# A change to a kernel

A Trainium2 kernel in raw Bass. Each change is traced through the code before it is run; then its result is given, and at the end why.

## The inputs

From the reference program:

~~~python
kernel_name = 'mk_flamingo_gated_d4_seqx_r4_1551c4'
~~~

The reference program's inputs, by name, type and shape:

~~~text
x: float32 [2, 1024, 256]
ctx_1024: float32 [2, 77, 256]
mask_BxS2_bf1: bool [2, 77]
g_xattn: float32 [4]
g_ffn: float32 [4]
L0_xattn_fm_w: float32 [16, 16]
L0_xattn_fm_b: float32 [16]
L0_xattn_fc_w: float32 [256, 512]
L0_xattn_fc_b: float32 [256]
L0_ffn_wg_red: float32 [16, 256]
L0_ffn_wg: float32 [8, 16]
L0_ffn_w1: float32 [8, 256, 1024]
L0_ffn_b1: float32 [8, 1024]
L0_ffn_w2: float32 [8, 1024, 256]
L0_ffn_b2: float32 [8, 256]
L1_xattn_W_lin: float32 [512, 256]
L1_xattn_b_lin: float32 [256]
L1_xattn_W_gate: float32 [512, 256]
L1_xattn_b_gate: float32 [256]
L1_ffn_gate_w: float32 [8, 256]
L1_ffn_w_gate: float32 [8, 256, 352]
L1_ffn_w_up: float32 [8, 256, 352]
L1_ffn_w_down: float32 [8, 352, 256]
L1_ffn_sw_gate: float32 [256, 352]
L1_ffn_sw_up: float32 [256, 352]
L1_ffn_sw_down: float32 [352, 256]
L1_ffn_shared_gate_w: float32 [1, 256]
L2_xattn_WQ: float32 [16, 256, 64]
L2_xattn_WK: float32 [16, 256, 64]
L2_xattn_WV: float32 [16, 256, 64]
L2_xattn_WO: float32 [1024, 256]
L2_ffn_w1: float32 [1024, 256]
L2_ffn_conv_w: float32 [1024, 1, 3]
L2_ffn_conv_b: float32 [1024]
L2_ffn_w2: float32 [256, 1024]
L3_xattn_g_x: float32 [256]
L3_xattn_b_x: float32 [256]
L3_xattn_g_l: float32 [256]
L3_xattn_b_l: float32 [256]
L3_xattn_Wq: float32 [256, 1024]
L3_xattn_Wkv: float32 [256, 2048]
L3_xattn_Wout: float32 [1024, 256]
L3_xattn_g_o: float32 [256]
L3_xattn_b_o: float32 [256]
L3_ffn_cn_w1: float32 [256, 256]
L3_ffn_cn_b1: float32 [256]
L3_ffn_cn_w2: float32 [256, 128]
L3_ffn_cn_b2: float32 [128]
L3_ffn_cn_w3: float32 [128, 64]
L3_ffn_cn_b3: float32 [64]
L3_ffn_cn_w4: float32 [64, 1]
L3_ffn_cn_b4: float32 [1]
L3_ffn_gc_w1: float32 [256, 128]
L3_ffn_gc_b1: float32 [128]
L3_ffn_gc_w2: float32 [128, 64]
L3_ffn_gc_b2: float32 [64]
L3_ffn_gc_w3: float32 [64, 1]
L3_ffn_gc_b3: float32 [1]
L3_ffn_adaptive_range: float32 [1]
~~~

## The kernel

This version passes the check below. Parts that the changes do not touch are left out, as marked.

~~~python
from contextlib import ExitStack
import numpy as np
import concourse.bass as bass
from concourse import mybir
F32 = mybir.dt.float32
BF16 = mybir.dt.bfloat16
U8 = mybir.dt.uint8
U32 = mybir.dt.uint32
ALU = mybir.AluOpType
ACT = mybir.ActivationFunctionType
AX = mybir.AxisListType
P = 128
B, S, D = 2, 1024, 256
T = B * S
NT = T // P
# ... lines 16 to 18 left out
C = 77
H = 16
HC = H * C
NG = 4
GC = HC // NG
# ... lines 24 to 36 left out
DH = 64
# ... lines 38 to 44 left out
def build(nc, A, out, stages=ALL_STAGES):
    ctx = ExitStack()
    with ctx:
        def sb(name, shape, dt=F32):
            return ctx.enter_context(nc.sbuf_tensor(name, shape, dt))
        def sem(name):
            return ctx.enter_context(nc.semaphore(name))
        X = sb("x_res", [P, NT, D])
# ... lines 53 to 68 left out
        WE = sb("w_even", [P, 9216])
        WO = sb("w_odd", [P, 8192])
        AR = sb("arena", [P, 16384])
        small = sb("small", [P, 640])
        zero = sb("zero_row", [P, DX])
        OT = sb("out_feat", [P, 4, S])
        PS = ctx.enter_context(nc.psum_tensor("ps", [P, 8, 512], F32))
        def cut(region, at, *shape, rows=P, dt=F32):
            n = int(np.prod(shape))
            words = n if dt == F32 else n // 2
            v = region[0:rows, at:at + words]
            if dt != F32:
                v = v.bitcast(dt)
            if len(shape) == 2:
                v = v.rearrange("p (a b) -> p a b", a=shape[0])
            if len(shape) == 3:
                v = v.rearrange("p (a b c) -> p a b c", a=shape[0], b=shape[1])
            return v
        s0_bd = cut(WE, 0, 2, P)
        s0_fct = cut(WE, 256, NG, D)
        s0_kf = cut(WE, 1280, NG, B * C)
        s0_fcb = cut(WE, 1896, D)
        s0_sgr = cut(WE, 2152, P)
# ... lines 92 to 98 stand in the diff
        s4_wk = cut(WE, 0, KD, H * DH)
        s4_wv = cut(WE, 2048, KD, H * DH)
        s4_wqt = cut(WE, 4096, 8, D)
        s4_wo = cut(WE, 6144, 8, D)
        s4_caus = cut(WE, 8192, GC)
        s4_mk = cut(AR, 0, B, KD, HC)
        s4_vo = cut(AR, 4928, B, NF, D)
# ... lines 106 to 111 stand in the diff
        rt_lg = cut(AR, 8288, T, rows=16)
        GW = 15776
        s1_wgr = cut(AR, GW, KD, 16)
        s1_wg = cut(AR, GW + 32, 16, rows=E0)
        s1_wgsq = cut(AR, GW + 48, 16, rows=E0)
        s1_wgn = cut(AR, GW + 64, 4, rows=E0)
        s1_wgu = cut(AR, GW + 68, 16, rows=E0)
        s1_wgt = cut(AR, GW + 84, E0, rows=16)
        s1_wrt = cut(AR, GW + 92, KD, P, rows=16)
        s1_gw = cut(AR, GW + 348, KD, E0)
        same_e = cut(AR, GW + 364, 8)
# ... lines 123 to 149 left out
        row_no = cut(small, 140, 1)
# ... lines 151 to 161 left out
        s2_n, s2_eps, s2_r = cut(small, 128, B, 4), cut(small, 136, 1), cut(small, 96, NT)
# ... lines 163 to 175 left out
        s5_cw = cut(small, 256, HID2 // P, 4)
        s5_n = cut(small, 288, 16)
        s5_nb, s5_mg = cut(small, 544, NT), cut(small, 560, 1)
        s5_am, s5_sc, s5_is = cut(small, 304, NT), cut(small, 320, NT), cut(small, 336, NT)
        s5_m2, s5_c2, s5_o2 = cut(small, 352, NT), cut(small, 368, NT), cut(small, 384, NT)
# ... lines 181 to 192 left out
        s6_rb = [cut(AR, 14080 + 256 * i, 4, DH) for i in range(2)]
        s6_z = [cut(AR, 14592 + 512 * i, 2, D) for i in range(2)]
        s6_cnt = cut(AR, 15616, KD, B * C)
        s6_mb = small[:, 568:568 + 40].bitcast(U8)[:, 0:B * C].rearrange("p (b c) -> p b c", b=B)
        s6_cn = cut(AR, 0, B, D, rows=C)
        s6_ot = [cut(xnf, S * c, S) for c in range(4)] + [OT[:, c, :] for c in range(4)]
        s6_gb = cut(small, 400, 4, KD)
        s6_cm, s6_nm = cut(small, 420, 2, 2), cut(small, 424, 2, 2)
        s6_sm, s6_rc = cut(small, 428, 2, 4), cut(small, 436, 2, 4)
# ... lines 202 to 223 left out
        s7_mean = cut(small, 512, KD, B)
        s7_gh1 = cut(small, 520, B)
        s7_gh2 = cut(small, 524, B)
        s7_gf = cut(small, 528, B)
        s7_cb = cut(small, 532, B)
        s7_ar6 = cut(small, 536, 3)
# ... lines 230 to 235 left out
        fct_in = sem("fct_in")
        stage_end = sem("stage_end")
        memset_done = sem("memset_done")
        dve_chain = sem("dve_chain")
        act_chain = sem("act_chain")
        wa_in = {s: sem(f"wa{s}_in") for s in (1, 3)}
        w_in = [sem(f"w{s}_in") for s in range(8)]
        ln_var, ln_std, ln_xn = sem("ln_var"), sem("ln_std"), sem("ln_xn")
        ln_tr, ln_fa, ln_fv = sem("ln_tr"), sem("ln_fa"), sem("ln_fv")
        prep_mm, prep_sb = sem("prep_mm"), sem("prep_sb")
# ... lines 246 to 251 stand in the diff
        dn_mm, dn_add = sem("dn_mm"), sem("dn_add")
        op0_sb, gv_sb = sem("op0_sb"), sem("gv_sb")
        lg_mm, lg_sa, lg_sv, lg_tr, sg3 = sem("lg_mm"), sem("lg_sa"), sem("lg_sv"), sem("lg_tr"), sem("sg3")
        tot_sb, row_pos = sem("tot_sb"), sem("row_pos")
        x2_ss, x2_x, x2_n = sem("x2_ss"), sem("x2_x"), sem("x2_n")
        x2_d = sem("x2_d")
        gv_ss, gv_n = sem("gv_ss"), sem("gv_n")
        rt_e, rt_x = sem("rt_e"), sem("rt_x")
        tanh_done = sem("tanh_done")
        x2_mm, x2_act, x2_dve = sem("x2_mm"), sem("x2_act"), sem("x2_dve")
# ... lines 262 to 276 left out
        s1n = SLOTS[1] if 1 in stages else 0
# ... lines 278 to 294 left out
        ends = {s: i + 1 for i, s in enumerate(stages)}
# ... lines 296 to 300 left out
        for s in stages:
            ln_no[s] = n
            n += 1 if s != 6 else 2
        half_no = {s: i for i, s in enumerate(x for x in stages if x != 5)}
        xn_no, m = {}, 0
        for s in stages:
# ... lines 307 to 309 left out
        for s in stages:
            tr_no[s] = n
            n += 0 if s == 5 else 1
        at_no = {s: i for i, s in enumerate(x for x in stages if x in (0, 4))}
        gt_no = {s: i for i, s in enumerate(x for x in stages if x in (1, 3))}
# ... lines 315 to 319 left out
        up_base = {1: 0, 3: E0 * NB if 1 in stages else 0}
        dn_base = {1: 0, 3: NT if 1 in stages else 0}
# ... lines 322 to 362 left out
        def _(sp):
# ... lines 364 to 380 left out
            def before(s):
                i = stages.index(s)
                if i >= 2:
                    sp.wait_ge(stage_end, 4 * (i - 1))
            def now(s):
                i = stages.index(s)
                if i >= 1:
                    sp.wait_ge(stage_end, 4 * i)
            def vo_trip0():
                for b in range(B):
                    sp.wait_ge(vo_sb, 6 + 8 * b)
                    if b == 0:
                        sp.wait_ge(op0_sb, 2)
# ... lines 394 to 398 left out
                    if b == 1:
                        sp.wait_ge(vo_in, 32)
                    flat = vo_dram[0, b].rearrange("h c d -> (h c) d")
                    sp.dma_start(s0_vo[:, b, 0:NF - 1], flat[0:(NF - 1) * P].rearrange("(f p) d -> p f d", p=P)).then_inc(vo_in, 16)
                    sp.dma_start(s0_vo[0:FL, b, NF - 1], flat[(NF - 1) * P:HC]).then_inc(vo_in, 16)
            def vo_trip(s):
                VO = s4_vo
                a = at_no[s]
# ... lines 407 to 415 left out
                for b in range(B):
                    flat = vo_dram[a, b].rearrange("h c d -> (h c) d")
                    sp.dma_start(VO[:, b, 0:NF - 1], flat[0:(NF - 1) * P].rearrange("(f p) d -> p f d", p=P)).then_inc(vo_in, 16)
                    sp.dma_start(VO[0:FL, b, NF - 1], flat[(NF - 1) * P:HC]).then_inc(vo_in, 16)
            def expert_tiles(st):
# ... lines 421 to 428 left out
                for i in range(SLOTS[st]):
# ... lines 430 to 434 left out
                    elif st == 3 and i == nb - 1:
# ... lines 436 to 467 left out
            for s in stages:
# ... lines 469 to 471 left out
                elif s == 1:
# ... lines 473 to 478 left out
                elif s == 2:
# ... lines 480 to 482 left out
                elif s == 3:
# ... lines 484 to 497 left out
                elif s == 4:
                    token_rows(3)
                    vo_trip(4)
                elif s == 5:
# ... lines 502 to 504 left out
                elif s == 6:
# ... lines 506 to 512 left out
                elif s == 7:
# ... lines 514 to 525 left out
        def _(pe):
            def mm(o, lhsT, rhs, start=True, stop=True, **kw):
                return pe.matmul(o, lhsT, rhs, start=start, stop=stop, **kw)
# ... lines 529 to 541 left out
            def router(st):
# ... lines 543 to 553 left out
                def logits(g):
# ... lines 555 to 558 left out
                    elif g == 0:
# ... lines 560 to 568 left out
                        last.then_inc(lg_tr, 1)
                turn(0)
                turn(1)
                logits(0)
                turn(2)
                logits(1)
                turn(3)
                logits(2)
                back(0)
                logits(3)
                back(1)
# ... lines 580 to 587 stand in the diff
                if s == 4:
                    vo_copied(pe, B * H - 2)
# ... lines 590 to 598 stand in the diff
                        u = t - 2
                        pe.wait_ge(at_p, t0 + u + 1)
                        if u >= 1:
                            pe.wait_ge(at_pta, t0 + u)
                            pe.wait_ge(at_ptv, t0 + u)
                        for f in range(NF):
                            rows = P if f < NF - 1 else FL
                            last = pe.transpose(PS[0:rows, 4 + f // 4, (f % 4) * P:(f % 4 + 1) * P],
                                                pr[:, u % 3, f * P:f * P + rows], ident[:, :])
                        last.then_inc(at_tr, 1)
# ... lines 609 to 615 stand in the diff
                            pe.wait_ge(vo_in, 64)
                        pe.wait_ge(at_pta, t0 + u + 1)
                        pe.wait_ge(at_ptv, t0 + u + 1)
                        if s == 4 and u == 4:
                            pe.wait_ge(q5_n, 1)
                            mm(PS[:, 7, D:D + 2], ones[:, :], s5_n[:, 0:2]).then_inc(q5_s, 1)
                        for f in range(NF):
                            rows = P if f < NF - 1 else FL
                            last = mm(PS[:, 7, 0:D], pt[0:rows, u % 2, f * P:(f + 1) * P], VO[0:rows, u // 8, f], start=(f == 0), stop=(f == NF - 1))
                        last.then_inc(at_o, 1)
            def stage0():
                pe.wait_ge(op0_sb, 1)
                for g in range(NG):
                    mm(PS[:, 4 + g, 0:B * C], s0_bd[:, g % 2], CT[:, g // 2, :]).then_inc(prep_mm, 1)
                def rows_turn(g):
# ... lines 631 to 636 left out
                    elif g == 1:
                        pe.wait_ge(op0_sb, 2)
# ... lines 639 to 645 left out
                def features(n):
                    tb, g = divmod(n, NG)
                    if n < 4:
                        pe.wait_ge(vo_sb, 3 + n)
                    elif n < 8:
# ... lines 651 to 655 left out
                        pe.wait_ge(ln_fv, tb + 1)
                    mm(PS[:, 4 + n % 4, :], s0_bd[:, g % 2], XNT[:, g // 2, tb * 512:(tb + 1) * 512]).then_inc(prep_mm, 1)
                def values(u, bank, c0):
                    b, h = divmod(u, H)
                    g, j = divmod(h, 4)
                    mm(PS[0:C, bank, c0:c0 + D], s0_kf[32 * j:32 * j + 32, g, b * C:(b + 1) * C], s0_fct[32 * j:32 * j + 32, g]).then_inc(vo_mm, 1)
                def fill(t):
                    if t == 0:
                        rows_turn(3)
                    if t < 3:
                        for n in range(4 * t + 4, 4 * t + 8):
# ... lines 667 to 673 stand in the diff
                    if t == NT + 2:
                        pe.wait_ge(gv_sb, 1)
                        pe.transpose(PS[0:16, 1, 0:E0], s1_wgu, ident[0:E0, 0:E0]).then_inc(gt_mm, 1)
                    if t == 2:
                        for u in range(16, 32):
                            i = (u - 16) % 4
                            if u < 20:
                                pe.wait_ge(prep_sb, 17 + i)
                            elif u >= 24:
                                pe.wait_ge(vo_sb, 7 + i)
                            values(u, 4 + i, D * ((u - 16) // 4 % 2))
                        pe.wait_ge(vo_sb, 14)
# ... lines 686 to 688 left out
                    values(u, u % 8, D * (u // 8))
                pe.wait_ge(const_in, 16 * 4)
                rows_turn(0)
                for n in range(4):
                    features(n)
                rows_turn(1)
                rows_turn(2)
                pe.wait_ge(op0_sb, 3)
                def score(t):
                    if t == 0:
                        pe.wait_ge(ln_fa, 2)
# ... lines 700 to 708 stand in the diff
                    last = mm(PS[:, 2, k * E0:(k + 1) * E0], s1_wrt[:, k], s1_wgt)
                last.then_inc(gt_mm, 1)
            def context4():
                pe.wait_ge(per["md_sb", 3], base["md_sb", 3] + SUB * SLOTS[3])
                pe.wait_ge(w_in[4], 16 * 5)
                for n in range(16):
                    w, c = (s4_wk, s4_wv)[n % 2], n // 2
                    if n >= 8 and n % 2 == 0:
                        pe.wait_ge(prep_sb, KT + (n - 8) // 2 + 1)
                    elif n >= 8:
# ... lines 719 to 724 left out
                for u in range(B * H):
                    h, kc = divmod(u, KD)
                    r = 64 * (h % 2)
                    if u >= 4:
                        pe.wait_ge(prep_sb, mk_no(u - 4))
                    mm(PS[:, u % 4, 0:B * C], s4_wqt[r:r + 64, h // 2, kc * P:(kc + 1) * P], s4_kt[r:r + 64, h // 2]).then_inc(prep_mm, 1)
                    b, h = divmod(u, H)
                    r = 64 * (h % 2)
                    if u >= 4:
                        vo_copied(pe, u - 4)
                    mm(PS[0:C, 4 + u % 4, 0:D], s4_vt[r:r + 64, h // 2, b * C:(b + 1) * C], s4_wo[r:r + 64, h // 2]).then_inc(vo_mm, 1)
                for u in range(B * H - 4, B * H):
                    pe.wait_ge(prep_sb, mk_no(u))
                    vo_copied(pe, u)
# ... lines 739 to 744 stand in the diff
                            last = mm(PS[:, g, 0:GC], XNT[:, k, t * P:(t + 1) * P], s4_mk[:, t // 8, k, g * GC:(g + 1) * GC],
# ... lines 746 to 752 stand in the diff
                sel = selc.rearrange("p t e -> p (t e)")
                mm(PS[:, 6, 0:P], sel, ones[:, :]).then_inc(per["ps_mm", st], 1)
                mm(PS[:, 4, 0:P], up_tri, sel, stop=False)
                pe.wait_ge(tot_sb, gt_no[st] + 1)
                mm(PS[:, 4, 0:P], tot_b, tile_m.rearrange("p t e -> p (t e)"), start=False)
                mm(PS[:, 4, P:P + 8], tot_b, same_e).then_inc(per["ps_mm", st], 1)
            def expert_tiles(st):
                n_up = HID0 // P if st == 1 else 3
                wts = s1_w if st == 1 else s3_w
                def turn(i):
# ... lines 763 to 869 left out
            def stage2():
                layer_norm(2)
                for u in range(4):
                    b, hb = divmod(u, 2)
# ... lines 874 to 888 left out
                for t in range(NT):
                    b, i = divmod(t, 8)
# ... lines 891 to 896 left out
            def stage5():
# ... lines 898 to 904 left out
                def hidden(n):
                    b, m = divmod(n, 8)
                    if n >= 8:
                        pe.wait_ge(h5_y1, n - 1)
                    elif n >= 3:
# ... lines 910 to 925 left out
                for i in range(NT + 3):
                    if i < 8:
                        hidden(8 + i)
                    if i < NT:
                        b, r = divmod(i, 8)
# ... lines 931 to 954 left out
            def stage6():
# ... lines 956 to 963 left out
                def piece(n, j, bank):
                    b, c = divmod(n, 8)
# ... lines 966 to 985 left out
                def scores(u):
                    n, qt = divmod(u, 8)
                    if qt == 0 and n == 0:
                        pe.wait_ge(c6_sb, 8)
                    elif qt == 0:
# ... lines 991 to 1160 left out
            for s in stages:
# ... lines 1162 to 1164 left out
        def _(act):
            chain = [0]
            def link(ins):
                chain[0] += 1
                ins.then_inc(act_chain, 1)
                act.wait_ge(act_chain, chain[0])
# ... lines 1171 to 1178 left out
            def layer_norm(s, gb=None):
                row_scale(ln_no[s])
                act.wait_ge(ln_nb, half_no[s] + 1)
                for g, tiles in enumerate(((8, 9, 10, 11), (12, 13), (14, 15), ())):
                    for t in tiles:
                        act.activation(XN[:, t, :], X[:, t, :], ACT.Identity, bias=ln_bias[:, t:t + 1], scale=lnrs[:, t:t + 1]).then_inc(ln_xa, 1)
                    if s in (1, 3) and g == 2:
                        logits_copy(s, 0)
                    act.wait_ge(ln_tr, 8 * tr_no[s] + 2 * g + 1)
                    dst = XNT[:, 0, g * 512:(g + 1) * 512]
                    if gb is None:
                        act.activation(dst, PS[:, 2 * g, :], ACT.Copy).then_inc(ln_fa, 1)
                    else:
# ... lines 1192 to 1209 stand in the diff
                        u = t - 2
                        act.wait_ge(at_tr, t0 + u + 1)
                        if u >= 2:
                            act.wait_ge(at_o, t0 + u - 1)
                        act.activation(pt[:, u % 2, 0:8 * P], PS[:, 4:6, :].rearrange("p a n -> p (a n)"), ACT.Copy).then_inc(at_pta, 1)
            def stage0():
                for g in range(NG):
                    act.wait_ge(prep_mm, g + 1)
                    act.activation(s0_kf[:, g, :], PS[:, 4 + g, 0:B * C], ACT.Exp, bias=s0_zb).then_inc(prep_sb, 1)
                act.activation(sqrt_cell, sqrt_cell, ACT.Sqrt)
                act.wait_ge(ln_var, 1)
                act.activation(lnsd[:, :], lnve[:, :], ACT.Sqrt).then_inc(ln_std, 1)
                def rows_norm(t):
                    act.activation(XN[:, t, :], X[:, t, :], ACT.Identity, bias=ln_bias[:, t:t + 1], scale=lnrs[:, t:t + 1]).then_inc(ln_xa, 1)
                def features(n):
                    tb, g = divmod(n, NG)
                    act.wait_ge(prep_mm, 4 + n + 1)
                    act.activation(s0_qf[:, g, tb * 512:(tb + 1) * 512], PS[:, 4 + n % 4, :], ACT.Exp, bias=s0_zb).then_inc(prep_sb, 1)
# ... lines 1228 to 1239 left out
                def ahead(t):
                    if t < 3:
                        features(4 * t + 4)
                        features(4 * t + 5)
                def behind(t):
                    if t < 3:
                        features(4 * t + 6)
                        features(4 * t + 7)
                    if t == 2:
                        for v in range(8):
# ... lines 1250 to 1256 stand in the diff
                for n in range(0, 16, 2):
                    act.wait_ge(prep_mm, KT + n + 1)
                    act.activation(s4_kt[:, n // 2], PS[:, n % 8, 0:B * C], ACT.Copy).then_inc(prep_sb, 1)
                for u in range(B * H):
                    h, kc = divmod(u, KD)
                    act.wait_ge(prep_mm, KT + 16 + u + 1)
                    act.activation(s4_mk[:, :, kc, h * C:(h + 1) * C], PS[:, u % 4, 0:B * C].rearrange("p (b c) -> p b c", b=B), ACT.Copy).then_inc(prep_sb, 1)
                    act.wait_ge(vo_mm, B * H + u + 1)
# ... lines 1265 to 1271 stand in the diff
                act.activation(rt[1][:, :, 0:E0], rt[1][:, :, 0:E0], ACT.Exp).then_inc(rt_e, 1)
                act.wait_ge(gt_mm, 4)
                act.activation(s1_rwt.rearrange("p (a n) -> p a n", a=4), PS[0:E0, 0:4, :], ACT.Copy).then_inc(gt_sb, 1)
                M = HID0 // P
                for i in range(SLOTS[1]):
                    q = i % 2
                    w = i % WBUF[1]
                    act.wait_ge(per["w1_in", 1, w], 32 * (i // WBUF[1] + 1))
                    if i >= 2:
                        act.wait_ge(per["md_mm", 1], base["md_mm", 1] + SUB * (i - 1))
                    for m in range(M):
                        act.wait_ge(per["mu_mm", 1], base["mu_mm", 1] + M * i + m + 1)
                        act.activation(s1_h[q][:, m], PS[:, (M * i + m) % 4, 0:TS], ACT.Gelu, bias=s1_bt[w][:, m:m + 1]).then_inc(per["mu_act", 1], 1)
            def stage3():
                layer_norm(3)
                act.wait_ge(rt_x, 1 + (1 if 1 in stages else 0))
                act.activation(rt[1][:, :, 0:E1], rt[1][:, :, 0:E1], ACT.Exp).then_inc(rt_e, 1)
# ... lines 1289 to 1304 left out
            def stage2():
                layer_norm(2)
                def tenth(u):
# ... lines 1308 to 1310 left out
                    act.activation(s2_t[:, u % 2], PS[0:C, u, :], ACT.Copy, scale=0.1).then_inc(x2_act, 1)
                def squares(b):
                    act.wait_ge(x2_dve, 2 * b + 2)
                    return act.activation(s2_sq[:, b], s2_a[:, b], ACT.Square, accum_out=s2_n[0:C, b, 0:1])
# ... lines 1315 to 1324 left out
                act.activation(s2_n[0:C, :, 1], s2_n[0:C, :, 0], ACT.Sqrt, bias=s2_eps[0:C]).then_inc(x2_ss, 1)
                act.wait_ge(x2_n, 1)
                for b in range(B):
                    act.activation(s2_a[:, b], s2_a[:, b], ACT.Exp, scale=s2_n[0:C, b, 3:4]).then_inc(x2_act, 1)
# ... lines 1329 to 1338 left out
            def stage5():
                row_scale(ln_no[5])
                act.wait_ge(q5_b, 1)
                def rows_norm(t):
                    act.activation(XN[:, t, :], X[:, t, :], ACT.Identity, bias=s5_nb[:, t:t + 1], scale=lnrs[:, t:t + 1]).then_inc(ln_xn, 1)
                def rows_round(t):
                    act.wait_ge(q5_b, 2 + t // 4)
                    act.activation(XN[:, t, :], XN[:, t, :], ACT.Identity, bias=s5_mg, scale=s5_sc[:, t:t + 1]).then_inc(q5_f, 1)
# ... lines 1347 to 1349 left out
                def middle_tap(n):
                    act.wait_ge(h5_mm, n + 1)
                    ps = PS[:, h5_pair(n):h5_pair(n) + 2, :].rearrange("p a n -> p (a n)")
                    act.activation(s5_y[n // 8][:, n % 8], ps, ACT.Identity, bias=s5_cw[:, n % 8, 3:4], scale=s5_cw[:, n % 8, 1:2]).then_inc(h5_y0, 1)
# ... lines 1354 to 1375 left out
                for i in range(NT + 3):
                    if i < 8:
                        middle_tap(8 + i)
                    if i < NT:
# ... lines 1380 to 1384 left out
                        act.activation(s5_q2f[i % 2], ps, ACT.Identity, bias=s5_mg, scale=s5_c2[:, i:i + 1]).then_inc(t5_f, 1)
                    if 1 <= i <= NT:
# ... lines 1387 to 1390 left out
                        act.activation(s5_q2[u % 2], s5_q2f[u % 2], ACT.Copy, bias=-MAGIC).then_inc(t5_q2, 1)
# ... lines 1392 to 1399 left out
            def stage6():
# ... lines 1401 to 1406 left out
                for k in range(KD):
                    last = act.activation(s6_cnt[:, k], PS[:, k, 0:B * C], ACT.Identity, bias=s6_gb[:, 1, k:k + 1], scale=s6_gb[:, 0, k:k + 1])
                last.then_inc(cn6_f, 1)
                def piece(n, j, bank):
                    kind, lo, hi = PIECES[j]
                    if kind == "q":
                        return act.activation(s6_q[n % 2][:, lo:hi], PS[:, bank, :], ACT.Copy, scale=DH ** -0.5)
# ... lines 1414 to 1429 left out
                for u in range(NU + 5):
# ... lines 1431 to 1438 left out
                    if u < NU:
# ... lines 1440 to 1442 left out
                        for h in range(2):
                            act.wait_ge(a6_mx, 2 * u + h + 1)
                            act.activation(s6_p[u % 2][h][:, 0:KV], s6_sc[h], ACT.Exp, bias=s6_nm[:, u % 2, h:h + 1],
                                           accum_out=s6_sm[:, g % 2, 2 * (u % 2) + h:2 * (u % 2) + h + 1]).then_inc(a6_p, 1)
# ... lines 1447 to 1457 left out
            def stage7():
                row_scale(ln_no[7])
                act.wait_ge(ln_nb, half_no[7] + 1)
                def rows_norm(t):
                    act.activation(XN[:, t, :], X[:, t, :], ACT.Identity, bias=ln_bias[:, t:t + 1], scale=lnrs[:, t:t + 1]).then_inc(ln_xa, 1)
# ... lines 1463 to 1474 left out
                def layer1(s, i):
# ... lines 1476 to 1478 left out
                    act.activation(s7_h1[:, m, tb * 512:(tb + 1) * 512], PS[:, j % 6, :], ACT.Gelu, bias=s7_b[:, m:m + 1]).then_inc(n7_act, 1)
# ... lines 1480 to 1485 left out
                for s in range(STEPS):
                    more = s + 1 < STEPS
                    for j in range(2):
                        tb = 2 * (s % 2) + j
                        act.wait_ge(n7_mm, n7(2, s, j) + 1)
                        act.activation(s7_h2[:, tb * 512:(tb + 1) * 512], PS[:, n7(2, s, j) % 6, :], ACT.Gelu, bias=s7_b[:, 2:3]).then_inc(n7_act, 1)
                    if s == 0:
                        act.wait_ge(gc7_mm, 1)
                        act.activation(s7_gh1, PS[:, 7, 0:B], ACT.Gelu, bias=s7_b[:, 4:5]).then_inc(gc7, 1)
# ... lines 1495 to 1497 left out
                    act.activation(s7_h3[:, s % 2], PS[:, n7(3, s) % 6, :], ACT.Gelu, bias=s7_b3[:, 3:4]).then_inc(n7_act, 1)
                    if s == 0:
                        act.wait_ge(gc7_mm, 2)
                        act.activation(s7_gh2[0:64], PS[0:64, 7, 8:8 + B], ACT.Gelu, bias=s7_b[0:64, 5:6]).then_inc(gc7, 1)
                    if more:
                        layer1(s + 1, 1)
                    if s == 0:
                        act.wait_ge(gc7_mm, 3)
                        act.activation(s7_gf, PS[:, 7, 16:16 + B], ACT.Sigmoid, bias=s7_b[:, 7:8]).then_inc(gc7, 1)
                    for j in range(2):
                        tb = 2 * (s % 2) + j
                        act.wait_ge(n7_mm, n7(4, s, j) + 1)
                        if s >= 2:
                            act.wait_ge(n7_dve, 2 * (s - 2) + j + 1)
                        act.activation(s7_c[:, tb * 512:(tb + 1) * 512], PS[:, n7(4, s, j) % 6, :], ACT.Sigmoid, bias=s7_b[:, 6:7]).then_inc(n7_act, 1)
                    if more:
                        layer1(s + 1, 2)
                        layer1(s + 1, 3)
            todo = {0: stage0, 1: stage1, 2: stage2, 3: stage3, 4: stage4, 5: stage5, 6: stage6, 7: stage7}
            for s in stages:
                todo[s]()
# ... lines 1519 to 1528 stand in the diff
            pool.tensor_tensor(X[:, :, :], X[:, :, :], s0_fcb.unsqueeze(1).broadcast_to([P, NT, D]), ALU.add).then_inc(x0_b, 1)
            pool.wait_ge(vo_in, 64)
            zeroed = [st for st in (1, 3) if st in stages]
            for st in zeroed:
                n = SLOTS[st] * SUB
                pool.dma_start(xs_dram[st].rearrange("(p a) d -> p a d", p=P), zero[:, :].unsqueeze(1).broadcast_to([P, n, DX])).then_inc(zero_out, 16)
            def expert_tiles(st):
                top = 1 if st == 1 else 2
                pool.wait_ge(zero_out, 16 * len(zeroed))
                for j in range(top):
# ... lines 1539 to 1550 left out
            for s in stages:
# ... lines 1552 to 1561 left out
        def _(dve):
            chain = [0]
            def link(ins):
                chain[0] += 1
                ins.then_inc(dve_chain, 1)
                dve.wait_ge(dve_chain, chain[0])
# ... lines 1568 to 1596 left out
            def router_weights(t):
                if t == 13:
                    dve.wait_ge(wa_in[1], 16 * 2)
                    link(dve.tensor_tensor(s1_wgsq, s1_wg, s1_wg, ALU.mult))
                    dve.tensor_reduce(s1_wgn[:, 0:1], s1_wgsq, AX.X, ALU.add).then_inc(gv_ss, 1)
                elif t == NT + 1:
                    dve.wait_ge(gv_n, 1)
                    link(dve.tensor_scalar(s1_wgn[:, 2:3], s1_wgn[:, 1:2], 1e-4, None, ALU.max))
                    link(dve.reciprocal(s1_wgn[:, 3:4], s1_wgn[:, 2:3]))
                    dve.tensor_scalar(s1_wgu, s1_wg, s1_wgn[:, 3:4], None, ALU.mult).then_inc(gv_sb, 1)
                    dve.wait_ge(gt_mm, 1)
                    dve.tensor_copy(s1_wrt.rearrange("p k n -> p (k n)"), PS[0:16, 0, 0:KD * P]).then_inc(gt_sb, 1)
                elif t == NT + 2:
                    dve.wait_ge(gt_mm, 2)
                    dve.tensor_copy(s1_wgt, PS[0:16, 1, 0:E0]).then_inc(gt_sb, 1)
# ... lines 1612 to 1624 stand in the diff
                        u = t - 4
                        dve.wait_ge(at_o, t0 + u + 1)
                        if s == 4 and u == 4:
                            dve.wait_ge(q5_s, 1)
                            link(dve.tensor_scalar(s5_n[:, 2:4], PS[:, 7, D:D + 2], 1.0 / (D * HID2), 1e-5, ALU.mult, ALU.max))
                        dve.scalar_tensor_tensor(out=X[:, u, :], in0=PS[:, 7, 0:D], scalar=gate, in1=X[:, u, :],
                                                 op0=ALU.mult, op1=ALU.add).then_inc(at_add, 1)
                        dve.wait_ge(at_add, t0 + u + 1)
# ... lines 1633 to 1641 stand in the diff
                            dve.wait_ge(at_tr, t0 + t - 2)
# ... lines 1643 to 1650 stand in the diff
                        if u >= 2:
                            dve.wait_ge(at_o, t0 + u - 1)
                        dve.tensor_copy(pt[:, u % 2, 8 * P:9 * P], PS[:, 6, 0:P])
                        dve.tensor_copy(pt[0:FL, u % 2, 9 * P:10 * P], PS[0:FL, 6, P:2 * P]).then_inc(at_ptv, 1)
# ... lines 1655 to 1663 stand in the diff
                        whole_numbers(t)
                    if s == 0:
                        router_weights(t)
                link(last)
            def whole_numbers(t):
                w1 = s5_w1.rearrange("p k n -> p (k n)")
                w2, w2i = s5_w2.rearrange("p k n -> p (k n)"), s5_w2i.rearrange("p k n -> p (k n)")
                if t == 1:
                    dve.wait_ge(w_in[5], 16 * 3)
                    dve.memset(s5_mg, MAGIC)
                    dve.tensor_reduce(s5_n[:, 0:1], w1, AX.X, ALU.add, apply_absolute_value=True)
                elif t == 2:
                    dve.tensor_reduce(s5_n[:, 1:2], w2, AX.X, ALU.add, apply_absolute_value=True).then_inc(q5_n, 1)
                elif t == 9:
# ... lines 1678 to 1680 left out
                elif t == 10:
                    link(dve.tensor_scalar(w1, w1, MAGIC + 1.0, MAGIC - 1.0, ALU.min, ALU.max))
                elif t == 11:
                    dve.tensor_scalar(w1, w1, MAGIC, None, ALU.subtract).then_inc(q5_w, 1)
                elif t == 12:
                    link(dve.tensor_scalar(w2, w2, s5_n[:, 5:6], MAGIC, ALU.mult, ALU.add))
                elif t == 13:
                    link(dve.tensor_scalar(w2, w2, MAGIC + 1.0, MAGIC - 1.0, ALU.min, ALU.max))
                elif t == 14:
                    dve.tensor_scalar(w2i, w2, MAGIC, None, ALU.subtract).then_inc(q5_w, 1)
            def stage0():
# ... lines 1692 to 1696 left out
                last.then_inc(op0_sb, 1)
# ... lines 1698 to 1710 left out
                    for t in range(4 * g, 4 * g + 4):
                        dve.tensor_scalar(XN[:, t, :], X[:, t, :], lnmv[:, t, 0:1], lnrs[:, t:t + 1], ALU.subtract, ALU.mult).then_inc(ln_xn, 1)
                def rows_copy(g):
                    for k in range(KD):
                        dve.wait_ge(ln_tr, 2 * g + k + 1)
                        dve.tensor_copy(XNT[:, k, g * 512:(g + 1) * 512], PS[:, (2, 0, 4, 6)[g] + k, :]).then_inc((ln_fa, ln_fv)[k], 1)
                rows_norm(0)
                for i in range(2):
                    dve.wait_ge(vo_mm, 9 + i)
                    last = dve.tensor_copy(vo_t[:, 0:2, i], PS[0:C, i, :].rearrange("p (a d) -> p a d", a=2))
                last.then_inc(op0_sb, 1)
# ... lines 1722 to 1733 stand in the diff
                    rows_copy(3)
                    dve.wait_ge(tanh_done, 1)
                    dve.wait_ge(w_in[0], 16)
                    dve.tensor_scalar(s0_fcb, s0_fcb, tg[:, 0:1], None, ALU.mult).then_inc(fcb_sb, 1)
                    dve.wait_ge(const_in, 16 * 4)
                    dve.memset(XNE[:, :, D:DX], 0.0)
                    dve.tensor_copy(identb[:, :], ident[:, :])
                attention(0, tg[:, 0:1], fill)
            def stage4():
                layer_norm(4)
                attention(4, tg[:, 2:3])
            def first_max(v, o, m, key):
                link(dve.tensor_reduce(m, v, AX.X, ALU.max))
                link(dve.tensor_tensor(o, v, m.unsqueeze(2).broadcast_to([P, NT, 8]), ALU.is_equal))
                link(dve.tensor_tensor(o, o, rt_io[:, 0:8].unsqueeze(1).broadcast_to([P, NT, 8]), ALU.mult))
                link(dve.tensor_reduce(key, o, AX.X, ALU.max))
                link(dve.tensor_tensor(o, o, key.unsqueeze(2).broadcast_to([P, NT, 8]), ALU.is_equal))
            def probs(logits, n):
                v = rt[1][:, :, 0:8]
                link(dve.tensor_reduce(rt1[0], logits, AX.X, ALU.max))
                dve.tensor_tensor(v, logits, rt1[0].unsqueeze(2).broadcast_to([P, NT, 8]), ALU.subtract).then_inc(rt_x, 1)
                dve.wait_ge(rt_e, n)
                link(dve.tensor_reduce(rt1[1], v, AX.X, ALU.add))
# ... lines 1757 to 1767 left out
            def places(st, sels, between=None):
# ... lines 1769 to 1782 left out
                for j, sel in enumerate(sels):
                    link(dve.tensor_tensor(tmp8, rk, sel, ALU.mult))
                    link(dve.tensor_reduce(pos_f[:, j], tmp8, AX.X, ALU.add))
# ... lines 1786 to 1789 left out
                link(dve.tensor_reduce(es_f, es_m, AX.X, ALU.add))
# ... lines 1791 to 1829 left out
            def stage1():
                layer_norm(1)
                dve.wait_ge(wa_in[1], 16 * 6)
                link(dve.tensor_reduce(same_e, ident[:, :].rearrange("p (t e) -> p e t", e=8), AX.X, ALU.add))
# ... lines 1834 to 1857 left out
            def stage3():
# ... lines 1859 to 1861 left out
                v = probs(rt[0][:, :, 0:E1], 1 + (1 if 1 in stages else 0))
# ... lines 1863 to 1894 left out
            def stage2():
                layer_norm(2)
                for u in range(4):
                    b, hb = divmod(u, 2)
# ... lines 1899 to 1930 left out
            def stage5():
# ... lines 1932 to 1937 left out
                def scales(g):
                    a, z = 4 * g, 4 * g + 4
                    dve.wait_ge(ln_xn, NT * xn_no[n] + z)
                    link(dve.tensor_reduce(s5_am[:, a:z], XN[:, a:z, :], AX.X, ALU.max, apply_absolute_value=True))
# ... lines 1942 to 1966 left out
                for i in range(NT + 4):
# ... lines 1968 to 1975 left out
                    if i < NT:
# ... lines 1977 to 1979 left out
                        link(dve.tensor_reduce(s5_m2[:, i:i + 1], ps, AX.X, ALU.max, apply_absolute_value=True))
# ... lines 1981 to 1991 left out
            def stage6():
# ... lines 1993 to 2010 left out
                def piece(n, j, bank):
                    kind, lo, hi = PIECES[j]
                    if kind == "q":
                        return dve.tensor_scalar(s6_q[n % 2][:, lo:hi], PS[:, bank, :], DH ** -0.5, None, ALU.mult)
# ... lines 2015 to 2049 left out
                for u in range(NU + 6):
                    even = u % 2 == 0
                    n, j = u // 8 + 1, u % 8
                    if even and 2 <= u <= NU:
# ... lines 2054 to 2058 left out
                        dve.tensor_copy(s6_rb[g % 2], s6_rc[:, g % 2].unsqueeze(2).broadcast_to([P, 4, DH])).then_inc(a6_rb, 1)
                    if u < NU:
                        dve.wait_ge(a6_s, 2 * u + 1)
                        link(dve.tensor_tensor(s6_both, s6_both, s6_mk[:, u // 64].unsqueeze(1).broadcast_to([P, 2, C]), ALU.add))
                        dve.tensor_reduce(s6_cm[:, u % 2], s6_both, AX.X, ALU.max, negate=True)
                        dve.wait_ge(a6_s, 2 * u + 2)
                        for h in range(2):
                            m = s6_nm[:, u % 2, h:h + 1]
                            link(dve.tensor_reduce(m, s6_main[h], AX.X, ALU.max, negate=True))
# ... lines 2068 to 2089 left out
            def stage7():
# ... lines 2091 to 2106 left out
                link(dve.tensor_reduce(s7_mean, XNT[:, :, :].rearrange("p k (b n) -> p k b n", b=B), AX.X, ALU.add))
# ... lines 2108 to 2139 left out
            for s in stages:
                todo[s]()
                meet(dve, s)
def layouts(i):
# ... lines 2144 to 2183 left out
    a["s4_wk"] = f["L2_xattn_WK"].transpose(1, 0, 2).reshape(D, H * DH)
    a["s4_wv"] = f["L2_xattn_WV"].transpose(1, 0, 2).reshape(D, H * DH)
    a["s4_wqt"] = f["L2_xattn_WQ"].transpose(0, 2, 1).reshape(H * DH, D)
# ... lines 2187 to 2191 left out
    a["s6_wk"], a["s6_wv"] = f["L3_xattn_Wkv"][:, :H * DH], f["L3_xattn_Wkv"][:, H * DH:]
# ... lines 2193 to 2224 left out
~~~

## The check

Each version is built for the chip and then run in the instruction-level simulator with its race detector on. The run must end, and the outputs must be finite and agree with the reference within bounds. A version can fail by a data race, a semaphore race, a deadlock, NaN or inf, wrong values, a read of memory that it has not written, or a refusal by the build. The simulator fills memory that was never written with NaN and refuses most reads of bytes that still belong to an earlier tile. The race detector takes semaphore waits and drains, with what follows from them, as order. Queue order serves between TensorE's matmuls and transposes, except in the row-tile case below; on another engine it does not order a compute instruction's write after an earlier compute instruction's read, whatever the distance. It also counts as data races, when nothing orders them, two engines on one PSUM bank and 32-partition quadrant, reads included; two matmuls from different row tiles of one tiling mode into one bank and quadrant; and two Pool instructions in which different Q7 cores both read or both write the same 16 partitions, the cores being counted from each operand's start partition. A wait on an engine's compute instruction covers its earlier compute instructions. Most reads of SBUF or PSUM bytes last written under another tensor's name are refused, padding included.

## Change 1, to the kernel above

~~~diff
--- before.py
+++ after.py
@@ -92,7 +92,7 @@
         s0_zb = cut(WE, 2280, 1)
         SC0 = 2304
         s0_qf = cut(AR, 0, NG, T)
-        s0_kfb = cut(AR, 8192, B, NG, GC)
+        s0_kfs = cut(AR, 8192, NG, B * C)
         s0_vo = cut(AR, 8192 + 2464, B, NF, D)
         vo_t = cut(WO, 0, 4, 8, D, rows=C)
         ln_bias, sqrt_cell = cut(small, 320, NT), cut(small, 141, 1)
@@ -106,6 +106,9 @@
         SC4 = 4928 + 5120
         s4_kt, s4_vt = (cut(OT[:, :, :].rearrange("p c n -> p (c n)"), at, 8, B * C) for at in (0, 1232))
         at_max, at_sum, at_rec = cut(small, 0, 2, H), cut(small, 32, 2, H), cut(small, 64, 2, H)
+        s0_nm = cut(small, 0, 2, 2, 8)
+        def s0_half(n):
+            return PS[:, 2 * (n % 2):2 * (n % 2) + 2, 0:GC]
         s1_w = [(cut(r, at, KD, HID0), cut(r, at + 2048, HID0 // P, D)) for r, at in ((WO, 0), (WO, 4096), (WE, 0))]
         s1_h = [cut(AR, 2048 * i, HID0 // P, TS) for i in range(2)]
         s1_bt = [cut(AR, 7168 + 8 * i, HID0 // P) for i in range(3)]
@@ -246,6 +249,7 @@
         vo_mm, vo_sb, vo_in = sem("vo_mm"), sem("vo_sb"), sem("vo_in")
         vo_out = [sem(f"vo_out{u}") for u in range(4)]
         we_in = {(s, i): sem(f"we{s}_{i}_in") for s, i in ((3, 1),)}
+        h0_s, h0_m, h0_e = sem("h0_s"), sem("h0_m"), sem("h0_e")
         at_s, at_sub, at_exp, at_p = sem("at_s"), sem("at_sub"), sem("at_exp"), sem("at_p")
         at_tr, at_pta, at_ptv, at_o, at_add = (sem("at_tr"), sem("at_pta"), sem("at_ptv"), sem("at_o"), sem("at_add"))
         gt_mm, gt_sb = sem("gt_mm"), sem("gt_sb")
@@ -580,8 +584,7 @@
                 back(2)
                 back(3)
             def attention(s, score, fill=None):
-                a = at_no[s]
-                t0 = NT * a
+                t0 = NT * at_no[s]
                 SCR, region, VO = (WE, SC0, s0_vo) if s == 0 else (AR, SC4, s4_vo)
                 pr = cut(SCR, region, 3, HC)
                 pt = cut(SCR, region + 3 * HC, 2, NF * P)
@@ -590,9 +593,7 @@
                     vo_copied(pe, B * H - 1)
                 for t in range(NT + 3):
                     if t < NT:
-                        if t >= 1:
-                            pe.wait_ge(at_sub, t0 + t)
-                        score(t).then_inc(at_s, 1)
+                        score(t)
                     if fill:
                         fill(t)
                     if 2 <= t < NT + 2:
@@ -609,7 +610,7 @@
                     if t >= 3:
                         u = t - 3
                         if u == 0:
-                            pe.wait_ge(vo_in, 32 if s == 0 else 64 * (a + 1))
+                            pe.wait_ge(vo_in, 32 if s == 0 else 128)
                         else:
                             pe.wait_ge(at_add, t0 + u)
                         if s == 0 and u == 8:
@@ -667,7 +668,7 @@
                             features(n)
                     if t == NT + 1:
                         pe.wait_ge(wa_in[1], 16 * 2)
-                        pe.wait_ge(at_sub, NT)
+                        pe.wait_ge(h0_e, 2 * NT)
                         for k in range(KD):
                             last = pe.transpose(PS[0:16, 0, k * P:(k + 1) * P], s1_wgr[:, k], ident[:, :])
                         last.then_inc(gt_mm, 1)
@@ -700,9 +701,16 @@
                         pe.wait_ge(ln_fv, 2)
                     if t % 4 == 0:
                         pe.wait_ge(prep_sb, 8 + t)
-                    for g in range(NG):
-                        last = mm(PS[:, g, 0:GC], s0_qf[:, g, t * P:(t + 1) * P], s0_kfb[:, t // 8, g])
-                    return last
+                    for n in (2 * t, 2 * t + 1):
+                        if n >= 2:
+                            pe.wait_ge(h0_e, n - 1)
+                        sc = s0_half(n)
+                        for g in range(NG):
+                            for i in range(2):
+                                r = 64 * (n % 2) + 32 * i
+                                last = mm(sc[:, i, g * C:(g + 1) * C], s0_qf[r:r + 32, g, t * P:(t + 1) * P],
+                                          s0_kfs[r:r + 32, g, (t // 8) * C:(t // 8 + 1) * C])
+                        last.then_inc(h0_s, 1)
                 attention(0, score, fill)
                 pe.wait_ge(gt_sb, 2)
                 for k in range(KD):
@@ -739,6 +747,8 @@
             def stage4():
                 layer_norm(4)
                 def score(t):
+                    if t >= 1:
+                        pe.wait_ge(at_sub, t)
                     for g in range(NG):
                         first = t % 8 == 0
                         for k in range(KD):
@@ -746,7 +756,7 @@
                                       start=(k == 0), stop=(k == KD - 1 and not first))
                         if first:
                             last = mm(PS[:, g, 0:GC], ident[:, :], s4_caus, start=False, stop=True)
-                    return last
+                    last.then_inc(at_s, 1)
                 attention(4, score)
             def places(st):
                 pe.wait_ge(per["ps_sel", st], base["ps_sel", st] + 1)
@@ -1192,18 +1202,29 @@
                         act.activation(dst, PS[:, 2 * g, :], ACT.Identity, bias=gb[:, 3, 0:1], scale=gb[:, 2, 0:1]).then_inc(ln_fa, 1)
                 if s in (1, 3):
                     logits_copy(s, 2)
-            def attention(s, scale, ahead=None, behind=None):
-                a = at_no[s]
-                t0 = NT * a
+            def attention(s, ahead=None, behind=None):
+                t0 = NT * at_no[s]
                 SCR, region = (WE, SC0) if s == 0 else (AR, SC4)
                 pr = cut(SCR, region, 3, HC)
                 pt = cut(SCR, region + 3 * HC, 2, NF * P)
                 for t in range(NT + 2):
                     if ahead:
                         ahead(t)
-                    if t < NT:
-                        act.wait_ge(at_sub, t0 + t + 1)
-                        act.activation(pr[:, t % 3], pr[:, t % 3], ACT.Exp, scale=scale).then_inc(at_exp, 1)
+                    if t < NT and s == 0:
+                        if t >= 3:
+                            act.wait_ge(at_tr, t - 2)
+                        for n in (2 * t, 2 * t + 1):
+                            act.wait_ge(h0_m, n + 1)
+                            sc = s0_half(n)
+                            for i in range(8):
+                                j, g = divmod(i, 4)
+                                h = 4 * g + 2 * (n % 2) + j
+                                last = act.activation(pr[:, t % 3, h * C:(h + 1) * C], sc[:, j, g * C:(g + 1) * C], ACT.Exp,
+                                                      bias=s0_nm[:, t % 2, n % 2, i:i + 1], accum_out=at_sum[:, t % 2, h:h + 1])
+                            last.then_inc(h0_e, 1)
+                    elif t < NT:
+                        act.wait_ge(at_sub, t + 1)
+                        act.activation(pr[:, t % 3], pr[:, t % 3], ACT.Exp, scale=DH ** -0.5).then_inc(at_exp, 1)
                     if behind:
                         behind(t)
                     if t >= 2:
@@ -1250,7 +1271,7 @@
                             h, i = divmod(v, 4)
                             act.wait_ge(vo_mm, 16 + 8 * h + 5 + i)
                             act.activation(vo_t[:, 2 + h, i:8:4], PS[0:C, 4 + i, :].rearrange("p (a d) -> p a d", a=2), ACT.Copy).then_inc(vo_sb, 1)
-                attention(0, 1.0 / 16.0, ahead, behind)
+                attention(0, ahead, behind)
                 act.wait_ge(gv_ss, 1)
                 act.activation(s1_wgn[:, 1:2], s1_wgn[:, 0:1], ACT.Sqrt).then_inc(gv_n, 1)
             def context4():
@@ -1265,7 +1286,7 @@
                     act.activation(vo_t[:, u // 8, u % 8], PS[0:C, 4 + u % 4, 0:D], ACT.Copy).then_inc(prep_sb, 1)
             def stage4():
                 layer_norm(4)
-                attention(4, DH ** -0.5)
+                attention(4)
             def stage1():
                 layer_norm(1)
                 act.wait_ge(rt_x, 1)
@@ -1519,10 +1540,8 @@
                 meet(act, s)
         @block.gpsimd
         def _(pool):
-            if 0 in stages:
-                pool.memset(s0_kfb, 0.0).then_inc(memset_done, 1)
             pool.memset(zero[:, :], 0.0).then_inc(memset_done, 1)
-            pool.wait_ge(memset_done, 2 if 0 in stages else 1)
+            pool.wait_ge(memset_done, 1)
             pool.wait_ge(fcb_sb, 1)
             pool.wait_ge(ln_xn, NT)
             pool.wait_ge(ln_xa, 8)
@@ -1612,13 +1631,18 @@
                 elif t == NT + 3:
                     dve.wait_ge(gt_mm, 3)
                     dve.tensor_copy(s1_gw.rearrange("p k e -> p (k e)"), PS[:, 2, 0:KD * E0]).then_inc(gt_sb, 1)
+            def most(n):
+                dve.wait_ge(h0_s, n + 1)
+                dve.tensor_reduce(s0_nm[:, n // 2 % 2, n % 2].rearrange("p (j g) -> p j g", j=2),
+                                  s0_half(n).rearrange("p j (g c) -> p j g c", g=4), AX.X, ALU.max, negate=True).then_inc(h0_m, 1)
             def attention(s, gate, fill=None):
-                a = at_no[s]
-                t0 = NT * a
+                t0 = NT * at_no[s]
                 SCR, region = (WE, SC0) if s == 0 else (AR, SC4)
                 pr = cut(SCR, region, 3, HC)
                 pt = cut(SCR, region + 3 * HC, 2, NF * P)
                 for t in range(NT + 4):
+                    if s == 0 and t < NT:
+                        most(2 * t)
                     if s == 0 and t == 4:
                         dve.wait_ge(x0_b, 1)
                     if t >= 4:
@@ -1633,9 +1657,13 @@
                         last = dve.bn_stats(lnst[:, u, :], X[:, u, :])
                         if s == 4 and u >= 1:
                             dve.bn_aggr(lnmv[:, u - 1, :], lnst[:, u - 1, :])
-                    if t < NT:
+                    if t < NT and s == 0:
+                        most(2 * t + 1)
+                        if t == 0:
+                            fill()
+                    elif t < NT:
                         q = t % 2
-                        dve.wait_ge(at_s, t0 + t + 1)
+                        dve.wait_ge(at_s, t + 1)
                         sc = PS[:, 0:4, 0:GC].rearrange("p g (h c) -> p g h c", h=4)
                         link(dve.tensor_reduce(at_max[:, q].rearrange("p (g h) -> p g h", g=4), sc, AX.X, ALU.max))
                         if t >= 3:
@@ -1643,8 +1671,6 @@
                         dve.tensor_tensor(pr[:, t % 3].rearrange("p (g h c) -> p g h c", g=4, h=4), sc,
                                           at_max[:, q].rearrange("p (g h) -> p g h", g=4).unsqueeze(3).broadcast_to([P, 4, 4, C]),
                                           ALU.subtract).then_inc(at_sub, 1)
-                        if fill and t == 0:
-                            fill()
                     if 2 <= t < NT + 2:
                         u = t - 2
                         dve.wait_ge(at_tr, t0 + u + 1)
@@ -1655,9 +1681,12 @@
                     if 1 <= t <= NT:
                         u = t - 1
                         q = u % 2
-                        dve.wait_ge(at_exp, t0 + u + 1)
                         hc = pr[:, u % 3].rearrange("p (h c) -> p h c", h=H)
-                        link(dve.tensor_reduce(at_sum[:, q], hc, AX.X, ALU.add))
+                        if s == 0:
+                            dve.wait_ge(h0_e, 2 * u + 2)
+                        else:
+                            dve.wait_ge(at_exp, u + 1)
+                            link(dve.tensor_reduce(at_sum[:, q], hc, AX.X, ALU.add))
                         link(dve.reciprocal(at_rec[:, q], at_sum[:, q]))
                         dve.tensor_tensor(hc, hc, at_rec[:, q].unsqueeze(2).broadcast_to([P, H, C]), ALU.mult).then_inc(at_p, 1)
                     if s == 4:
@@ -1722,12 +1751,8 @@
                 rows_copy(0)
                 rows_norm(1)
                 dve.engine_nop().then_inc(ln_xn, 8)
-                dve.wait_ge(memset_done, 1)
                 dve.wait_ge(prep_sb, NG)
-                for j in range(4):
-                    last = dve.tensor_copy(s0_kfb[32 * j:32 * j + 32, :, :, j * C:(j + 1) * C].rearrange("p b g c -> p g b c"),
-                                           s0_kf[32 * j:32 * j + 32].rearrange("p g (b c) -> p g b c", b=B))
-                last.then_inc(op0_sb, 1)
+                dve.tensor_scalar(s0_kfs, s0_kf, 1.0 / 16.0, None, ALU.mult).then_inc(op0_sb, 1)
                 rows_copy(1)
                 rows_copy(2)
                 def fill():
~~~

### Trace

1. Hunks in order.
- `s0_kfb` (2464 words, AR 8192) becomes `s0_kfs` (616 words).
- `s0_nm` takes small 0..31, and `s0_half(n)` names banks 0,1 for even n and 2,3 for odd n.
- New semaphores are `h0_s`, `h0_m`, `h0_e`.
- PE attention drops the common `at_sub` wait and `at_s` increment. The `vo_in` constant becomes 128. `fill(NT+1)` waits `h0_e` 32.
- The stage 0 score uses K=32 matmuls in two halves. The stage 4 score gets its own `at_sub`/`at_s`.
- In stage 0, ACT does eight Exp per half with bias and accumulator.
- Pool loses one memset.
- DVE gains `most`, drops the subtract and sum in stage 0, and replaces four copies by one `tensor_scalar`.

2. Values and indices. Partition 32j of `s0_qf` holds head 4g+j. The matmul uses `r = 64 * (n % 2) + 32 * i`, so j = 2(n%2)+i, and the output is bank 2(n%2)+i at columns gC. Exp uses `j, g = divmod(i, 4)` and `h = 4 * g + 2 * (n % 2) + j`. For n=1, i=5: j=1, g=1, h=7, read from bank 3 columns 77..153, written by r=96, g=1. Head 7 is 4+3, so this agrees. `most` writes (j g) order, so entry 5 is j=1, g=1, the same cell. The old formula was exp((s-max)/16). Now `s0_kfs` carries 1/16 and the bias is -max, with the same result. The batch slice `(t // 8) * C` matches the (b c) order of `s0_kf`.

3. Are the operands legal? K=32 slices start at 0/32/64/96, as `values` does. N=77 lies inside one bank. The `tensor_reduce` input is [P,2,4,77] with output [P,2,4]. The Exp bias is a [P,1] fp32 SBUF cell. `accum_out` and `negate=True` are forms used in stage 6. PSUM is read by ACT and DVE only. Four `start=True` matmuls share a bank; the Trainium skill's PSUM page says `first_mm` clears bits and not data, and nothing accumulates here.

4. Do different row tiles meet in a bank? Bank 0 gets r=0, bank 1 r=32, bank 2 r=64, bank 3 r=96 on every trip. `values` at bank u%8 uses j=u%4, the same tile per bank. The later 8-row transpose into bank 1 and the 16-row matmul into bank 2 are row tile 0, unlike the scores there. They follow `pe.wait_ge(h0_e, 2 * NT)`, which needs all 32 halves read, so the score matmuls have finished.

5. PSUM reuse. Half n waits `h0_e` >= n-1, which means Exp of half n-2 is complete. n=2 waits 1 (half 0), n=17 waits 16 (half 15), n=31 waits 30 (half 29). Each Exp waits `h0_m` n+1, so DVE and ACT never read one half together. While DVE reads half n, ACT can only be on n-1, in the other two banks. Halves 0 and 1 have no `h0_e` wait; `ln_fa` 2 and `ln_fv` 2 cover rows_copy(0) in banks 2,3 and rows_copy(1) in banks 0,1. `op0_sb` 3 covers earlier DVE copies. The old first trip had the same footprint.

6. Can `s0_nm` be overwritten early? The slot is (t%2, n%2), so most(n) replaces half n-4. most(n) waits `h0_s` n+1, and PE issued that half after `h0_e` n-1, past half n-4. Ordered through PE.

7. Can `at_sum` be overwritten early? ACT at tile t writes slot t%2, last read by the reciprocal of u=t-2 in DVE trip t-1. The `at_tr` wait t-2 proves only u=t-3, which is not enough, and at t=2 there is no such wait at all. But the first Exp waits `h0_m` 2t+1, which most(2t) gives at the start of DVE trip t, after `link(dve.reciprocal(...))` of trip t-1. A wait covers earlier DVE instructions, so the gap is filled. In the other direction, DVE waits `h0_e` 2u+2 before the reciprocal, and the increment on `last` covers all eight Exp of each half.

8. `pr` slots. ACT writes slot t%3. For t=3 it waits `at_tr` 1, transpose of tile 0; for t=15, `at_tr` 13, tile 12. The DVE normalisation of that slot precedes `at_p` and so the transpose. All 16 heads are written (h for n even: 4g, 4g+1; odd: 4g+2, 4g+3), so the DVE read of `hc` finds no gap.

9. Deadlock, first trips. PE score(0) gives `h0_s` 1,2 before fill(0). DVE most(0), most(1), then `fill()` waits for rows_turn(3), which PE fill(0) issues. ACT ahead(0) needs features 4,5 from PE fill(0), then Exp 0,1 with `h0_m` 1,2 already available. PE score(1) needs `h0_e` 1 and 2, from ACT trip 0. In fill(2), `prep_sb` 17..20 needs features 12..15, two of them in behind(2) after Exp 4,5. These need most(4), most(5), fed by score(2), which stands before fill(2). No cycle.

10. Middle trip t=8. PE half 16 needs `h0_e` 15, half 17 needs 16, both ACT trip 7. ACT trip 7 needs `at_tr` 5 (PE trip 6) and `h0_m` 16. most(15) in DVE trip 7 follows the wait `at_o` 4, given by PE u=3 in trip 6. DVE trip 8 then waits `at_tr` 7, PE trip 8 after its score. All point backwards. At the end, t=16: DVE u=15 waits `h0_e` 32, ACT trip 15. PE fill(17) waits 32, reachable.

11. Stage 4 counts. `at_s`, `at_sub`, `at_exp` now rise only in stage 4. PE waits `at_sub` t, ACT t+1, DVE `at_s` t+1 and `at_exp` u+1: each starts at zero and fits. `at_tr`, `at_p`, `at_o`, `at_add`, `at_pta`, `at_ptv` still rise in both stages and keep t0=16. `vo_in` 128 equals the old 64*2.

12. Removed memset. `memset_done` now totals 1, and Pool waits 1. The only other printed waiter, on DVE, went with it. `s0_kfs` is written whole before `op0_sb` 3 and needs no zeros. It depends on `prep_sb` NG, the four ACT writes of `s0_kf`. The count of `op0_sb` stays 3. Whether an omitted line waits for `memset_done` 2 or a stage 0 value of `at_sub` cannot be seen.

13. Overlap of regions. `s0_kfs` spans 8192..8807 and `s0_vo` begins at 10656. `rt_lg` at 8288 comes in stage 1, after the ACT wait on `ln_tr` from PE, later than every score matmul. `s0_nm` shares `small` and its bytes with `at_max`, one tensor name, and stage 4 is far behind.

14. Weighing. No printed line yields a fault. The riskiest new access is the ACT accumulator write to `at_sum[:, t % 2]`, closed by `act.wait_ge(h0_m, n + 1)` behind the linked reciprocal. The remaining risk lies in waits in omitted lines. The forecast is that the version will pass.

Verdict before the run: it passes the check (chance of passing: 88 in 100).

### Result

The version passed the check.

## Why change 1 passed

A near version failed with a data race:

~~~text
PsumBankConflict: PSUM bank conflict (core 0): DVE READ(ps) and the earlier PE WRITE(ps) both use PSUM bank 0, partitions 0-31, and nothing orders them: the earlier instruction is PE instruction #61 and engine DVE is only synchronized with PE instructions through #56.
Prior Instruction I-1892 :  PE Matmult out=[dt.float32@ps_set+231:[[4096, 128], [1, 77]]] in=[dt.float32@arena_set+8654:[[16384, 32], [1, 77]], dt.float32@arena_set+6144:[[16384, 32], [1, 128]]] start_tensor_calc=True stop_tensor_calc=True tile_size=(32, 128) tile_position=(0, 0) 
[cut]
~~~

From that version to this one (the hunks that bear on the fault; one other is left out):

~~~diff
--- before.py
+++ after.py
@@ -109,5 +109,5 @@
         s0_nm = cut(small, 0, 2, 2, 8)
         def s0_half(n):
-            return PS[:, 0:4, (n % 3) * 2 * C:(n % 3) * 2 * C + 2 * C]
+            return PS[:, 2 * (n % 2):2 * (n % 2) + 2, 0:GC]
         s1_w = [(cut(r, at, KD, HID0), cut(r, at + 2048, HID0 // P, D)) for r, at in ((WO, 0), (WO, 4096), (WE, 0))]
         s1_h = [cut(AR, 2048 * i, HID0 // P, TS) for i in range(2)]
@@ -703,12 +703,12 @@
                         pe.wait_ge(prep_sb, 8 + t)
                     for n in (2 * t, 2 * t + 1):
-                        if n >= 3:
-                            pe.wait_ge(h0_e, n - 2)
+                        if n >= 2:
+                            pe.wait_ge(h0_e, n - 1)
                         sc = s0_half(n)
-                        for i in range(2):
-                            g = 2 * (n % 2) + i
-                            for j in range(4):
-                                last = mm(sc[:, j, i * C:(i + 1) * C], s0_qf[32 * j:32 * j + 32, g, t * P:(t + 1) * P],
-                                          s0_kfs[32 * j:32 * j + 32, g, (t // 8) * C:(t // 8 + 1) * C])
+                        for g in range(NG):
+                            for i in range(2):
+                                r = 64 * (n % 2) + 32 * i
+                                last = mm(sc[:, i, g * C:(g + 1) * C], s0_qf[r:r + 32, g, t * P:(t + 1) * P],
+                                          s0_kfs[r:r + 32, g, (t // 8) * C:(t // 8 + 1) * C])
                         last.then_inc(h0_s, 1)
                 attention(0, score, fill)
@@ -1634,6 +1634,6 @@
             def most(n):
                 dve.wait_ge(h0_s, n + 1)
-                dve.tensor_reduce(s0_nm[:, n // 2 % 2, n % 2].rearrange("p (j g) -> p j g", j=4),
-                                  s0_half(n).rearrange("p j (g c) -> p j g c", g=2), AX.X, ALU.max, negate=True).then_inc(h0_m, 1)
+                dve.tensor_reduce(s0_nm[:, n // 2 % 2, n % 2].rearrange("p (j g) -> p j g", j=2),
+                                  s0_half(n).rearrange("p j (g c) -> p j g c", g=4), AX.X, ALU.max, negate=True).then_inc(h0_m, 1)
             def attention(s, gate, fill=None):
                 t0 = NT * at_no[s]
~~~

The easiest place to break is PE writing the next half while DVE still reads the current one. `most(n)` waits only for `h0_s` n+1, while PE may already be at half n+1.

The near version's `s0_half` spread each half over banks 0 to 3 and separated halves only by column. Its message names a write at column 231 of bank 0, with arena offset 8654 = 8192 + 3·154 (g=3, b=0) and 6144 = 3·2048 + 0 (t=0). That is half 1, i=1, j=0. By the near loop it is the fifth matmul of half 1, so #56 is the last of half 0, the point to which DVE was synchronized. The DVE read is therefore likely `most(0)`, on columns 0 to 153 of the same bank. Disjoint columns do not help: the check's text and the PSUM page both make bank and quadrant the unit.

The passing line `return PS[:, 2 * (n % 2):2 * (n % 2) + 2, 0:GC]` puts half 0 in banks 0,1 and half 1 in banks 2,3. Half n+2 returns to the banks of half n only after `pe.wait_ge(h0_e, n - 1)`, which for n+2 is n+1, so Exp of half n is done. That Exp waited `h0_m` n+1, so the DVE read is done too. Heads were regrouped so that two row tiles fill two banks, one row tile per bank.

On a chip. No chip run of this version is shown, and a pass in the simulator leaves that open.

The trace in hindsight. The forecast was right. Step 5 decided it: it followed bank reuse through `h0_e` and `h0_m` and placed the neighbouring half "in the other two banks". It spelled out the DVE and ACT pair; the DVE and PE pair that broke the near version follows from the same counts but was not spelled out. Step 4 closed the row-tile question that the regrouping raises.

Step 9 rested partly on left-out waits in `rows_turn` and `features`, and step 13 on the unseen body of `logits_copy`. Step 12 left open an unseen waiter on `memset_done` or on a stage 0 value of `at_sub`; the pass settles that no such wait hangs.

To carry over. When a PSUM score buffer is split so that one engine fills a part while another reads a part, check that parts alive together lie in different banks (or quadrants), since separate columns of one bank still conflict, and that the wait before reuse covers every reader of that bank.
